# A change to a kernel

A Trainium2 kernel in raw Bass. Each change is traced through the code before it is run; then its result is given, and at the end why.

## The inputs

From the reference program:

~~~python
kernel_name = 'mk_flamingo_gated_d2_seqx_r4_f7d096'
~~~

The reference program's inputs, by name, type and shape:

~~~text
x: float32 [1, 2048, 256]
ctx_2048: float32 [1, 1601, 512]
mask_BxS2_if0: int32 [1, 1601]
mask_BxS2_ik0: int32 [1, 1601]
g_xattn: float32 [2]
g_ffn: float32 [2]
L0_xattn_W_in: float32 [256, 256]
L0_xattn_b_in: float32 [256]
L0_xattn_g_res: float32 [256]
L0_xattn_g_init: float32 [512]
L0_ffn_router_w: float32 [256, 8]
L0_ffn_router_b: float32 [8]
L0_ffn_w1: float32 [8, 256, 2048]
L0_ffn_w2: float32 [8, 1024, 256]
L1_xattn_b: float32 [1]
L1_ffn_rw1: float32 [256, 1024]
L1_ffn_rb1: float32 [1024]
L1_ffn_rw2: float32 [1024, 8]
L1_ffn_rb2: float32 [8]
L1_ffn_w1: float32 [8, 256, 1024]
L1_ffn_b1: float32 [8, 1024]
L1_ffn_w2: float32 [8, 1024, 256]
L1_ffn_b2: float32 [8, 256]
~~~

## The kernel

This version passes the check below. Parts that the changes do not touch are left out, as marked.

~~~python
from contextlib import ExitStack
import numpy as np
import concourse.bass as bass
from concourse import mybir
F32 = mybir.dt.float32
F32R = mybir.dt.float32r
I32 = mybir.dt.int32
U32 = mybir.dt.uint32
BF16 = mybir.dt.bfloat16
ALU = mybir.AluOpType
ACT = mybir.ActivationFunctionType
AX = mybir.AxisListType
P = 128
D = 256
T = 2048
NC = T // P
S2 = 1601
NK = 13
REM = S2 - 12 * P
E = 8
FF = 1024
NT0 = T // P + E - 1
NT1 = 2 * T // P + E - 1
EPS = 1e-5
MASKED = -1e30
BEYOND = -3e38
# ... lines 27 to 29 left out
C_N = 1346
SMN = 2960
# ... lines 32 to 55 left out
    def __init__(self, sem):
        self.sem, self.n = sem, 0
    def step(self, e, made):
        self.n += 1
        made.then_inc(self.sem, 1)
        e.wait_ge(self.sem, self.n)
def build(nc, cst, x, ctx_2048, plen, kmask, g_xattn, g_ffn, W_in, b_in, g_res, g_init, rw0, rb0, w01, w02,
          att_b, rw1, rb1, rw2, rb2, w11, w12, b12, out):
    es = ExitStack()
    with es:
        def sb(name, shape, dt=F32):
            return es.enter_context(nc.sbuf_tensor(name, shape, dt))[:, :]
        def sem(name):
            return es.enter_context(nc.semaphore(name))
        X = sb("X", [P, NC * D]).rearrange("p (c d) -> p c d", d=D)
        WS = [sb(f"WS{i}", [P, 6144]) for i in range(2)]
        KS = sb("KS", [P, E * NK * P], F32R).rearrange("p (h k) -> p h k", h=E)
        V = sb("V", [P, NK * D]).rearrange("p (c d) -> p c d", d=D)
        Z0 = sb("Z0", [P, 4096])
        Z1 = sb("Z1", [P, 4096])
        QS = [sb(f"QS{i}", [P, 2048], F32R).rearrange("p (h q) -> p h q", h=4) for i in range(2)]
        AK = [sb(f"AK{i}", [P, 1024], F32R).rearrange("p (h c) -> p h c", h=8) for i in range(2)]
        AU = [sb(f"AU{i}", [P, 512], F32R).rearrange("p (h c) -> p h c", h=4) for i in range(2)]
        MBH = sb("MBH", [P, 2 * NK], F32R)
        CT = sb("CT", [P, C_N])
        SM = sb("SM", [P, SMN])
        SI = sb("SI", [P, 128], I32)
        CK = Z1[:, 0:NK * D].rearrange("p (c d) -> p c d", d=D)
        PQ = es.enter_context(nc.psum_tensor("PQ", [P, 2048], F32))[:, :]
        PB = [PQ[:, 512 * i:512 * i + 512] for i in range(4)]
        PB += [es.enter_context(nc.psum_tensor(f"PB{i}", [P, 512], F32))[:, :] for i in range(4, 8)]
        def scratch(name, rows):
            return nc.dram_tensor(name, [rows, D], F32, kind="Internal").ap()
        dep_d, xs0, ys0, xs1, ys1 = (scratch(n, r) for n, r in (
            ("dep_d", NK * P), ("xs0", NT0 * P), ("ys0", NT0 * P), ("xs1", NT1 * P), ("ys1", NT1 * P)))
        at = [0]
        def sm(n):
            at[0] += n
            assert at[0] <= SMN, at[0]
            return SM[:, at[0] - n:at[0]]
        ident, ones = CT[:, C_ID:C_ID + P], CT[:, C_ONE:C_ONE + P]
        gates, tg, attb, gres = sm(4), sm(4), sm(1), sm(2)
        rw0s, rb0s, rb1s, rw2s, rb2s = sm(16), sm(8), sm(8), sm(64), sm(8)
        ssk, ssv, rs, mb = sm(NK), sm(NK), sm(NK), sm(NK)
        st6, mv, rst, rst2, nh = sm(NC * 6), sm(NC * 2), sm(NC), sm(NC), sm(16)
# ... lines 101 to 103 left out
        m1, m2, pr, tt, pos = sm(NC), sm(NC), sm(2 * NC), sm(NC), sm(2 * NC)
        cnt, nti, bi, bas = sm(E), sm(E), sm(E), sm(E)
        mxx, sc7 = sm(80), sm(280)
        plugi, posi, eidi, ntii, mski = SI[:, 0:16], SI[:, 16:48], SI[:, 48:88], SI[:, 88:96], SI[:, 96:109]
# ... lines 108 to 111 left out
        LOH = Z0[:, 2304:2304 + NK * P].rearrange("p (j q) -> p j q", q=P)
# ... lines 113 to 116 left out
        DR = [Z0[:, 1792 + 256 * i:2048 + 256 * i] for i in range(2)]
        zero = WS[1][:, 3072:5120]
        HIN = [WS[1][:, 256 * i:256 * i + 256] for i in range(4)]
        HT = [WS[1][:, 1024 + 256 * i:1280 + 256 * i] for i in range(4)]
        DG = [WS[1][:, 2048 + 256 * i:2304 + 256 * i] for i in range(4)]
        XN, XT = HIN, HT
        FXL = [Z0[:, 256 * i:256 * i + 256] for i in range(2)]
        FXT = [Z0[:, 512 + 256 * i:768 + 256 * i] for i in range(2)]
        FS = [Z0[:, 1024 + 512 * i:1536 + 512 * i] for i in range(4)]
        FY = [Z0[:, 3072 + 256 * i:3328 + 256 * i] for i in range(2)]
        FB = [Z0[:, 3584 + 256 * i:3840 + 256 * i] for i in range(2)]
        GR = [Z1[:, 256 * i:256 * i + 256] for i in range(8)]
        RW1 = Z0[:, 0:2048].rearrange("p (k n) -> p k n", k=2)
        QT = [Z0[:, 2048 + 128 * i:2176 + 128 * i] for i in range(2)]
        REC, OT = Z0[:, 2304:2816], Z0[:, 2816:3328]
        MP = [Z0[:, 3328 + 16 * i:3344 + 16 * i] for i in range(2)]
        MX = Z0[:, 3360:3364]
        PT = [Z1[:, 512 * i:512 * i + 512] for i in range(8)]
        PT += [WS[0][:, 2048 + 512 * i:2560 + 512 * i] for i in range(8)]
        ACC = [WS[i][:, 0:2048] for i in range(2)]
        PIECE = 402
        XR = [Z1[:, 256 * i:256 * i + 256] for i in range(4)]
        XG = [Z1[:, 1024 + 1024 * i:2048 + 1024 * i].rearrange("p (k q) -> p k q", k=2) for i in range(2)]
        HR = [Z1[:, 3072 + 512 * i:3584 + 512 * i] for i in range(2)]
        LT = Z0[0:8, 2048:2560]
# ... lines 142 to 147 left out
        d_sc = [[sem(f"d_sc{l}{i}") for i in range(4)] for l in range(2)]
        d_up = [[sem(f"d_up{l}{i}") for i in range(2)] for l in range(2)]
        d_down = [[sem(f"d_down{l}{i}") for i in range(2)] for l in range(2)]
        d_bias = [sem(f"d_bias{i}") for i in range(2)]
        d_xl = [[sem(f"d_xl{l}{i}") for i in range(2)] for l in range(2)]
        d_y = [[sem(f"d_y{l}{i}") for i in range(2)] for l in range(2)]
        d_gr = [[sem(f"d_gr{l}{i}") for i in range(8)] for l in range(2)]
        d_rw1, d_out = sem("d_rw1"), sem("d_out")
        v_pad, p_set, a_tg = sem("v_pad"), sem("p_set"), sem("a_tg")
        v_len, t_plg, v_loh, v_hst, v_cn, v_plug = (sem(n) for n in ("v_len", "t_plg", "v_loh", "v_hst", "v_cn", "v_plug"))
        a_ss, v_pw, p_pw = sem("a_ss"), sem("v_pw"), sem("p_pw")
        v_u, t_dep, v_dep, v_win = sem("v_u"), sem("t_dep"), sem("v_dep"), sem("v_win")
        v_hin, t_hin, a_ht, t_h, v_x1 = sem("v_hin"), sem("t_hin"), sem("a_ht"), sem("t_h"), sem("v_x1")
# ... lines 161 to 163 left out
        v_flag, t_flag, v_mbh, v_ka, t_ka = (sem(n) for n in ("v_flag", "t_flag", "v_mbh", "v_ka", "t_ka"))
        t_tr, a_tr, t_up, t_down, v_y = (
            [sem(f"{n}{l}") for l in range(2)] for n in ("t_tr", "a_tr", "t_up", "t_down", "v_y"))
        a_silu, v_h, a_h = sem("a_silu"), sem("v_h"), sem("a_h")
        v_x2, v_qn, p_q, t_q, a_q, t_pc, v_pc, v_m, t_m, a_m = (
            sem(n) for n in ("v_x2", "v_qn", "p_q", "t_q", "a_q", "t_pc", "v_pc", "v_m", "t_m", "a_m"))
        t_s, a_p, p_acc, t_v, v_rec, a_ot, v_ot, t_ot, v_x3 = (
            sem(n) for n in ("t_s", "a_p", "p_acc", "t_v", "v_rec", "a_ot", "v_ot", "t_ot", "v_x3"))
        t_xr, v_xr, v_xg, t_hr, a_hr, t_lm, v_lt, t_lt = (
            sem(n) for n in ("t_xr", "v_xr", "v_xg", "t_hr", "a_hr", "t_lm", "v_lt", "t_lt"))
        v_x4 = sem("v_x4")
        vc = Chain(sem("v_own"))
        pc = Chain(sem("p_own"))
        bank_of = {}
        def landed(i, slots):
            return 16 * (i // slots + 1)
        def val_done(n, kc, hh):
            before = 80 * n + 4 * kc + 4 * max(0, (kc - 1) // 2)
            return before + hh + (5 if kc and kc % 2 == 0 else 1)
        def acc_done(n, kc, hh):
            return 24 * n + 4 * (max(kc, 1) // 2) + hh + 1
        def on_pool(kc):
            return kc == 0 or kc % 2 == 1
        def interleaved(maxima, scores, values, attended, turned_out, into_x):
            side = iter(())
            for step in range(8 * NK + 1):
                n, kc = divmod(step, NK)
                if kc == 0:
                    side = maxima(n + 1) if n < 7 else iter(())
                    next(side, None)
                left = (5, 5, 6)[kc % 3] if kc < NK - 1 else 0
                if n < 8:
                    for hh in range(4):
                        scores(n, kc, hh)
                        if kc:
                            next(side, None)
                        if kc == 3 and hh == 1 and n:
                            into_x(n - 1)
                    for _ in range(left - (4 if kc else 0)):
                        next(side, None)
                if step:
                    m, j = divmod(step - 1, NK)
                    values(m, j)
                    if j == NK - 1:
                        attended(m)
                if kc == 2 and n and n < 8:
                    turned_out(n - 1)
            turned_out(7)
            into_x(7)
        block = es.enter_context(nc.Block())
        @block.tensor
        def _(e):
            def turned(ring, key, ins, done):
                b = ring["banks"][ring["n"] % len(ring["banks"])]
                ring["n"] += 1
                bank_of[key] = b
                if ring["free"].get(b):
                    e.wait_ge(*ring["free"][b])
                ring["free"][b] = done
                for i, v in enumerate(ins):
                    t = e.transpose(PB[b][:, i * P:i * P + P], v, ident)
                return t
# ... lines 226 to 246 left out
            for c in range(NC + 2):
                if c < NC:
# ... lines 249 to 254 left out
                    e.transpose(PB[4 + c % 2][:, 0:P], HIN[c % 4][:, 0:P], ident)
                    e.transpose(PB[4 + c % 2][:, P:2 * P], HIN[c % 4][:, P:2 * P], ident).then_inc(t_hin, 1)
                b = c - 1
                if 0 <= b < NC:
# ... lines 259 to 282 left out
            def ranks(l):
                n = E * NC * (1 + l)
                e.wait_ge(v_oh[l], 1)
                e.matmul(PB[4][:, 0:n], CT[:, C_U:C_U + P], OH[:, 0:n], start=True, stop=True)
                e.matmul(PB[5][:, 0:n], ones, OH[:, 0:n], start=True, stop=True).then_inc(t_rank[l], 1)
# ... lines 288 to 292 left out
            def experts(l, nt, ring, extra):
                up_n = 2 * FF if l == 0 else FF
                def turn_x(i):
                    e.wait_ge(d_xl[l][i % 2], landed(i, 2))
                    turned(ring, ("x", l, i), [FXL[i % 2][:, k * P:k * P + P] for k in range(2)],
                           (a_tr[l], ring["n"] + 1)).then_inc(t_tr[l], 1)
                    bank_of["xt", l, i] = ring["n"]
                def up(c):
                    i, n = divmod(c, 2)
                    w = WS[i % 2][:, 0:2 * up_n].rearrange("p (k n) -> p k n", k=2)
                    if n == 0:
                        e.wait_ge(a_tr[l], bank_of["xt", l, i])
                        e.wait_ge(d_up[l][i % 2], landed(i, 2))
                    if l == 0 and c >= 2:
                        e.wait_ge(v_h, c - 1)
                    if l == 1 and c >= 4:
                        e.wait_ge(a_h, c - 3)
                    for part in range(2 - l):
                        bank = PB[2 * (c % 2) + part] if l == 0 else PB[c % 4]
                        for j in range(4):
                            o = part * FF + (4 * n + j) * P
                            for k in range(2):
                                t = e.matmul(bank[:, j * P:j * P + P], w[:, k, o:o + P], FXT[i % 2][:, k * P:k * P + P],
                                             start=k == 0, stop=k == 1)
                        t.then_inc(t_up[l], 1)
                def down(c):
                    i, n = divmod(c, 2)
                    w = WS[i % 2][:, 4096:6144].rearrange("p (c n) -> p c n", c=8)
                    y = PB[6 + i % 2][:, 0:D]
                    e.wait_ge((v_h, a_h)[l], c + 1)
                    if n == 0:
                        e.wait_ge(d_down[l][i % 2], landed(i, 2))
                        if i >= 2:
                            e.wait_ge(v_y[l], i - 1)
                    for j in range(4):
                        t = e.matmul(y, FS[c % 4][:, j * P:j * P + P], w[:, 4 * n + j, :],
                                     start=n == 0 and j == 0, stop=n == 1 and j == 3)
                    t.then_inc(t_down[l], 1)
                turn_x(0)
                for c in range(2 * nt + 1):
                    if c < 2 * nt:
                        up(c)
                    if c % 2 == 0 and c // 2 + 1 < nt:
                        turn_x(c // 2 + 1)
                    if c >= 1:
                        down(c - 1)
                    extra(c)
            ring0 = {"banks": (4, 5), "n": 0, "free": {4: (v_flag, 3), 5: (v_flag, 3)}}
            def keys(c):
                if c % 2 == 0 and 1 <= c // 2 <= NK:
                    k = c // 2 - 1
                    e.wait_ge(v_ka, k + 1)
                    for f in range(2):
                        t = turned(ring0, ("k", k, f), [AK[k % 2][:, 4 * f + h, :].bitcast(F32) for h in range(4)],
                                   (a_tr[0], ring0["n"] + 1))
                        t.then_inc(t_tr[0], 1)
                        bank_of["kt", k, f] = ring0["n"]
            experts(0, NT0, ring0, keys)
            ring = {"banks": (4, 5, 3), "n": 0, "free": dict(ring0["free"])}
            def maxima(n):
                hf = n % 2
                q = QS[n % 2]
                def turn_q(t4):
                    j = 4 * n + t4
                    e.wait_ge(p_q, j + 1)
                    turned(ring, ("q", j), [AK[j % 2][:, h, :].bitcast(F32) for h in range(4)],
                           (a_q, j + 1)).then_inc(t_q, 1)
                def turn_m(t4):
                    j = 4 * n + t4
                    e.wait_ge(v_m, j + 1)
                    turned(ring, ("m", j), [AU[j % 2][:, h, :].bitcast(F32) for h in range(4)],
                           (a_m, j + 1)).then_inc(t_m, 1)
                turn_q(0)
                yield
                for t4 in range(4):
                    e.wait_ge(a_q, 4 * n + t4 + 1)
                    for i in range(16):
                        h, s = divmod(i, 4)
                        r = 16 * (4 * n + t4) + i
                        b = ring["banks"][ring["n"] % 3]
                        ring["n"] += 1
                        bank_of["pc", r] = b
                        if ring["free"].get(b):
                            e.wait_ge(*ring["free"][b])
                        ring["free"][b] = (v_pc, r + 1)
                        e.matmul(PB[b][:, 0:PIECE], q[:, h, t4 * P:t4 * P + P],
                                 KS[:, 4 * hf + h, s * PIECE:(s + 1) * PIECE], start=True,
                                 stop=True).then_inc(t_pc, 1)
                        if i == 6 and t4 < 3:
                            turn_q(t4 + 1)
                        if i == 8 and t4:
                            turn_m(t4 - 1)
                        yield
                turn_m(3)
            def scores(n, kc, hh):
                g = 52 * n + 4 * kc + hh
                if kc == 0 and hh == 0:
                    e.wait_ge(a_m, 4 * n + 4)
                if g >= 3:
                    e.wait_ge(a_p, g - 2)
                e.matmul(PB[g % 3], KS[:, 4 * (n % 2) + hh, kc * P:kc * P + P], QS[n % 2][:, hh, :],
                         start=True, stop=True).then_inc(t_s, 1)
            def summed(n, kc, start, stop, src):
                for hh in range(4):
                    e.matmul(PB[7][32 * hh:32 * hh + 32, :], ones[:, 0:32], src(hh), start=start, stop=stop,
                             tile_position=(0, 32 * hh)).then_inc(t_v, 1)
            def values(n, kc):
                hf = n % 2
                g = 52 * n + 4 * kc
                e.wait_ge(a_p, g + 4)
                if kc == 0 and n:
                    e.wait_ge(a_ot, n)
                for hh in range(4):
                    e.matmul(PB[6][32 * hh:32 * hh + 32, :], V[:, kc, (4 * hf + hh) * 32:(4 * hf + hh) * 32 + 32],
                             PT[(g + hh) % 16], start=kc == 0, stop=kc == NK - 1,
                             tile_position=(0, 32 * hh)).then_inc(t_v, 1)
                if not on_pool(kc):
                    if kc == 2 and n:
                        e.wait_ge(v_rec, n)
                    summed(n, kc, kc == 2, False, lambda hh: PT[(g + hh) % 16])
                if kc == NK - 1:
                    e.wait_ge(p_acc, acc_done(n, NK - 2, 3))
                    summed(n, kc, False, True, lambda hh: ACC[n % 2][:, 512 * hh:512 * hh + 512])
            def turned_out(n):
                e.wait_ge(v_ot, n + 1)
                turned(ring, ("o", n), [OT[:, j * P:j * P + P] for j in range(4)], (v_x3, n + 1)).then_inc(t_ot, 1)
            for _ in maxima(0):
                pass
            interleaved(maxima, scores, values, lambda n: None, turned_out, lambda n: None)
            def lm(g, f):
                m = 8 * g + f
                e.wait_ge(a_hr, m + 1)
                if f == 0 and g:
                    e.wait_ge(v_lt, g)
                e.matmul(PB[6][0:8, :], rw2s[:, 8 * f:8 * f + 8], HR[m % 2], start=f == 0, stop=f == 7).then_inc(t_lm, 1)
            for g in range(4):
# ... lines 429 to 433 left out
                for f in range(9):
                    if f < 8:
                        m = 8 * g + f
                        if f == 0:
                            e.wait_ge(v_xg, 4 * g + 4)
                        if m == 0:
                            e.wait_ge(d_rw1, 16)
                            e.wait_ge(a_p, 416)
                            e.wait_ge(v_rec, 8)
                            e.wait_ge(a_ot, 8)
                        if m >= 3:
                            e.wait_ge(a_hr, m - 2)
                        for k in range(2):
                            t = e.matmul(PB[m % 3], RW1[:, k, f * P:f * P + P], XG[g % 2][:, k, :], start=k == 0,
                                         stop=k == 1)
# ... lines 449 to 461 left out
        def _(e):
            def stats(c):
                vc.step(e, e.bn_stats(st6[:, 6 * c:6 * c + 6], X[:, c, :]))
                e.bn_aggr(mv[:, 2 * c:2 * c + 2], st6[:, 6 * c:6 * c + 6]).then_inc(vc.sem, 1)
                vc.n += 1
            def inv_std(a=0, b=NC):
                e.wait_ge(vc.sem, vc.n)
                e.tensor_scalar(rst[:, a:b], var[:, a:b], EPS, None, ALU.add).then_inc(v_pw, 1)
            e.memset(CK[:, 12, :], 0.0).then_inc(v_pad, 1)
            e.memset(V[:, 12, :], 0.0).then_inc(v_pad, 1)
# ... lines 472 to 512 left out
            def evac_dep(c):
                e.wait_ge(t_dep, c + 1)
                if c >= 2:
                    e.wait_ge(d_dep[c % 2], landed(c - 2, 2))
                e.tensor_tensor(DR[c % 2], PB[6 + c % 2][:, 0:D], bIB, ALU.add).then_inc(v_dep, 1)
# ... lines 518 to 561 left out
                def pick(k, m, done=None):
                    vc.step(e, e.tensor_reduce(m, l3, AX.X, ALU.max))
                    vc.step(e, e.tensor_tensor(a3, l3, m.unsqueeze(2).broadcast_to([P, NC, E]), ALU.is_lt))
                    vc.step(e, e.scalar_tensor_tensor(a3, a3, 100.0, iota, ALU.mult, ALU.add))
                    vc.step(e, e.tensor_reduce(tt, a3, AX.X, ALU.min))
                    vc.step(e, e.tensor_tensor(oh[:, k * NC:(k + 1) * NC, :], iota,
                                               tt.unsqueeze(2).broadcast_to([P, NC, E]), ALU.is_equal))
# ... lines 569 to 633 left out
            def experts(l, nt, extra):
                def gated(c):
                    h = FS[c % 4]
                    e.wait_ge(t_up[l], 2 * c + 2)
                    e.wait_ge(a_silu, c + 1)
                    e.tensor_tensor(h, h, PB[2 * (c % 2) + 1], ALU.mult).then_inc(v_h, 1)
                def out_row(i):
                    y = PB[6 + i % 2][:, 0:D]
                    e.wait_ge(t_down[l], 2 * i + 2)
                    if i >= 2:
                        e.wait_ge(d_y[l][i % 2], landed(i - 2, 2))
                    if l == 0:
                        e.tensor_copy(FY[i % 2], y).then_inc(v_y[l], 1)
                    else:
                        e.wait_ge(d_bias[i % 2], landed(i, 2))
                        e.tensor_tensor(FY[i % 2], y, FB[i % 2], ALU.add).then_inc(v_y[l], 1)
                for c in range(2 * nt + 1):
                    if c < 2 * nt and l == 0:
                        gated(c)
                    if c >= 2 and c % 2 == 0:
                        out_row((c - 2) // 2)
                    extra(c)
            def keys(c):
                if c % 2 == 1 and c // 2 < NK:
# ... lines 658 to 662 left out
                    if k >= 2:
                        e.wait_ge(t_tr[0], bank_of["kt", k - 2, 1])
                    e.tensor_copy(a[:, :, 0:32], k3).then_inc(vc.sem, 1)
                    vc.n += 1
                    e.tensor_copy(a[:, :, 32:64], k3)
                    for j, o in ((0, 96), (1, 98)):
                        e.tensor_copy(a[:, :, o:o + 1], MBH[:, j * NK + k:j * NK + k + 1].bitcast(F32)
                                      .unsqueeze(1).broadcast_to([P, E, 1]))
                    e.wait_ge(vc.sem, vc.n)
                    e.tensor_tensor(a[:, :, 64:96], k3, a[:, :, 0:32].bitcast(F32), ALU.subtract).then_inc(v_ka, 1)
            experts(0, NT0, keys)
            def added(g):
                for c in range(4 * g, 4 * g + 4):
                    e.wait_ge(d_gr[0][c % 8], landed(c, 8))
                    e.scalar_tensor_tensor(X[:, c, :], GR[c % 8], pr[:, c:c + 1], X[:, c, :], ALU.mult,
                                           ALU.add).then_inc(v_x2, 1)
                    e.wait_ge(v_x2, c + 1)
                    stats(c)
            def query_norms(a, b):
                e.tensor_scalar(rst2[:, a:b], rst[:, a:b], flag[:, 2:3], None, ALU.mult).then_inc(v_qn, 1)
            def split(j):
                au = AU[j % 2]
                mp = MP[j % 2].rearrange("p (h s) -> p h s", s=4)
                e.wait_ge(v_pc, 16 * j + 16)
                if j >= 2:
                    e.wait_ge(t_m, j - 1)
                e.tensor_reduce(MX, mp, AX.X, ALU.max)
                vc.step(e, e.tensor_reduce(au[:, :, 97:98], mp, AX.X, ALU.max))
                e.tensor_tensor(au[:, :, 99:100], MX.unsqueeze(2), au[:, :, 97:98].bitcast(F32),
                                ALU.subtract).then_inc(v_m, 1)
            def maxima(n):
                yield
                for t4 in range(4):
                    j = 4 * n + t4
                    for i in range(16):
                        r = 16 * j + i
                        e.wait_ge(t_pc, r + 1)
                        if i == 0 and j >= 2:
                            e.wait_ge(v_m, j - 1)
                        e.tensor_reduce(MP[j % 2][:, i:i + 1], PB[bank_of["pc", r]][:, 0:PIECE], AX.X,
                                        ALU.max).then_inc(v_pc, 1)
                        if i == 15:
                            split(j)
                        yield
            def attended(n):
                e.wait_ge(t_v, 80 * n + 80)
                e.reciprocal(REC, PB[7]).then_inc(v_rec, 1)
                e.wait_ge(v_rec, n + 1)
                e.wait_ge(a_ot, n + 1)
                e.tensor_tensor(OT, OT, REC, ALU.mult).then_inc(v_ot, 1)
            def into_x(n):
                qg, hf = divmod(n, 2)
                e.wait_ge(t_ot, n + 1)
                v = X[:, 4 * qg:4 * qg + 4, hf * P:hf * P + P]
                e.scalar_tensor_tensor(v, PB[bank_of["o", n]].rearrange("p (c d) -> p c d", c=4), tg[:, 1:2], v, ALU.mult,
                                       ALU.add).then_inc(v_x3, 1)
                if hf:
                    e.wait_ge(v_x3, n + 1)
                    for c in range(4 * qg, 4 * qg + 4):
                        stats(c)
            added(0)
            inv_std(0, 4)
            e.wait_ge(p_pw, 5)
            query_norms(0, 4)
            for i, _ in enumerate(maxima(0)):
                if i in (8, 20, 32):
                    added((i + 4) // 12)
            inv_std(4, NC)
            e.wait_ge(p_pw, 6)
            query_norms(4, NC)
            interleaved(maxima, lambda *a: None, lambda *a: None, attended, lambda n: None, into_x)
            inv_std()
            e.wait_ge(p_pw, 7)
            e.wait_ge(t_v, 640)
            for g in range(4):
                for t4 in range(4):
                    c = 4 * g + t4
# ... lines 740 to 746 left out
                    e.tensor_copy(XG[g % 2][:, :, t4 * P:t4 * P + P],
                                  PB[bank_of["xr", c]][:, 0:D].rearrange("p (k q) -> p k q", k=2)).then_inc(v_xg, 1)
                e.wait_ge(t_lm, 8 * g + 8)
                if g:
# ... lines 751 to 755 left out
            for c in range(NC):
                if c >= 4:
                    e.wait_ge(d_sc[1][c % 4], 2 * landed(c - 4, 4))
                e.tensor_scalar(XR[c % 4], X[:, c, :], mean[:, c:c + 1], rst[:, c:c + 1], ALU.subtract,
                                ALU.mult).then_inc(v_xs[1], 1)
            experts(1, NT1, lambda c: None)
            for c in range(NC):
                for k in range(2):
                    s = (2 * c + k) % 8
                    e.wait_ge(d_gr[1][s], landed(c, 4))
                    e.scalar_tensor_tensor(X[:, c, :], GR[s], pr[:, k * NC + c:k * NC + c + 1], X[:, c, :], ALU.mult,
                                           ALU.add).then_inc(v_x4, 1)
                    e.wait_ge(v_x4, 2 * c + k + 1)
        @block.scalar
        def _(e):
# ... lines 771 to 802 left out
            def experts(l, nt, extra):
                def turn_x(i):
                    e.wait_ge(t_tr[l], bank_of["xt", l, i])
                    if i >= 2:
                        e.wait_ge(t_up[l], (2 - l) * 2 * (i - 1))
                    e.activation(FXT[i % 2], PB[bank_of["x", l, i]][:, 0:D], ACT.Copy).then_inc(a_tr[l], 1)
                def gated(c):
                    i, n = divmod(c, 2)
                    e.wait_ge(t_up[l], 2 * c + 1 if l == 0 else c + 1)
                    if c >= 4:
                        e.wait_ge(t_down[l], c - 3)
                    if l == 0:
                        e.activation(FS[c % 4], PB[2 * (c % 2)], ACT.Silu).then_inc(a_silu, 1)
                    else:
                        for j in range(4):
                            o = 2 * FF + 4 * n + j
                            t = e.activation(FS[c % 4][:, j * P:j * P + P], PB[c % 4][:, j * P:j * P + P], ACT.Silu,
                                             bias=WS[i % 2][:, o:o + 1])
                        t.then_inc(a_h, 1)
                turn_x(0)
                for c in range(2 * nt + 1):
                    if c < 2 * nt:
                        gated(c)
                    if c % 2 == 0 and c // 2 + 1 < nt:
                        turn_x(c // 2 + 1)
                    extra(c)
            def keys(c):
                if c % 2 == 0 and 1 <= c // 2 <= NK:
                    k = c // 2 - 1
                    for f in range(2):
                        e.wait_ge(t_tr[0], bank_of["kt", k, f])
                        e.activation(KS[:, 4 * f:4 * f + 4, k * P:k * P + P],
                                     PB[bank_of["k", k, f]].rearrange("p (h k) -> p h k", h=4),
                                     ACT.Copy).then_inc(a_tr[0], 1)
            experts(0, NT0, keys)
            def maxima(n):
                q = QS[n % 2]
                def turn_q(t4):
                    j = 4 * n + t4
                    e.wait_ge(t_q, j + 1)
                    if n >= 2 and t4 == 0:
                        e.wait_ge(t_s, 52 * (n - 1))
                    e.activation(q[:, :, t4 * P:t4 * P + P], PB[bank_of["q", j]].rearrange("p (h k) -> p h k", h=4),
                                 ACT.Copy).then_inc(a_q, 1)
                def turn_m(t4):
                    j = 4 * n + t4
                    e.wait_ge(t_m, j + 1)
                    e.activation(q[96:128, :, t4 * P:t4 * P + P],
                                 PB[bank_of["m", j]][96:128, :].rearrange("p (h k) -> p h k", h=4),
                                 ACT.Copy).then_inc(a_m, 1)
                turn_q(0)
                yield
                for t4 in range(4):
                    for i in range(16):
                        if i == 6 and t4 < 3:
                            turn_q(t4 + 1)
                        if i == 8 and t4:
                            turn_m(t4 - 1)
                        yield
                turn_m(3)
            def scores(n, kc, hh):
                g = 52 * n + 4 * kc + hh
                e.wait_ge(t_s, g + 1)
                if g >= 16:
                    m, rest = divmod(g - 16, 52)
                    k, h = divmod(rest, 4)
                    e.wait_ge(t_v, val_done(m, k, h))
                    if on_pool(k):
                        e.wait_ge(p_acc, acc_done(m, k, h))
                else:
                    e.wait_ge(v_x2, NC)
                e.activation(PT[g % 16], PB[g % 3], ACT.Exp).then_inc(a_p, 1)
            def attended(n):
                e.wait_ge(t_v, 80 * n + 80)
                if n:
                    e.wait_ge(t_ot, n)
                e.activation(OT, PB[6], ACT.Copy).then_inc(a_ot, 1)
            for _ in maxima(0):
                pass
            interleaved(maxima, scores, lambda *a: None, attended, lambda n: None, lambda n: None)
            for m in range(32):
                f = m % 8
                e.wait_ge(t_hr, m + 1)
                if m >= 2:
# ... lines 887 to 892 left out
        def _(e):
# ... lines 894 to 903 left out
            for t in AK:
                e.memset(t[:, :, 97:98].bitcast(F32), -1.0).then_inc(p_set, 1)
                e.memset(t[:, :, 99:100].bitcast(F32), -1.0).then_inc(p_set, 1)
            def power(v, n):
                e.wait_ge(v_pw, n)
                e.tensor_tensor(v, v, nh[:, 0:v.shape[1]], ALU.pow).then_inc(p_pw, 1)
            power(rs, 1)
            power(rst, 2)
            power(rst2, 3)
            e.wait_ge(v_plug, 1)
            e.wait_ge(d_dep[0], landed(NK - 1, 2))
            e.wait_ge(d_dep[1], landed(NK - 2, 2))
            for c in range(NC):
                if c >= 4:
                    e.wait_ge(v_x1, c - 3)
                e.indirect_dma_start(DG[c % 4], None, dep_d, bass.IndirectOffsetOnAxis(
                    ap=plugi[:, c:c + 1].bitcast(U32), axis=0)).then_inc(d_dg[c % 4], 16)
            power(rst, 4)
            e.wait_ge(v_pos[0], 1)
            e.wait_ge(d_clear[0], 48)
            for c in range(NC):
                e.wait_ge(v_xs[0], c + 1)
                e.indirect_dma_start(xs0, bass.IndirectOffsetOnAxis(ap=posi[:, c:c + 1].bitcast(U32), axis=0),
                                     XN[c % 4], None).then_inc(d_sc[0][c % 4], 16)
            def fetched(g):
                for c in range(4 * g, 4 * g + 4):
                    if c >= 8:
                        e.wait_ge(v_x2, c - 7)
                    e.indirect_dma_start(GR[c % 8], None, ys0, bass.IndirectOffsetOnAxis(
                        ap=posi[:, c:c + 1].bitcast(U32), axis=0)).then_inc(d_gr[0][c % 8], 16)
            e.wait_ge(d_y[0][0], landed(NT0 - 1, 2))
            e.wait_ge(d_y[0][1], landed(NT0 - 2, 2))
            e.wait_ge(v_y[0], NT0)
            def queries(j):
                n, t4 = divmod(j, 4)
                qg, hf = divmod(n, 2)
                c = 4 * qg + t4
                a, qt = AK[j % 2], QT[j % 2]
                q3 = qt.rearrange("p (h d) -> p h d", h=4)
                e.wait_ge(v_qn, 2 if qg else 1)
                if j < 2:
                    e.wait_ge(t_tr[0], bank_of["kt", NK - 1, 1])
                    for o, v in ((96, 1.0), (97, 0.0), (98, 1.0), (99, 0.0)):
                        e.memset(a[:, 0:4, o:o + 1].bitcast(F32), v)
                else:
                    e.wait_ge(t_q, j - 1)
                pc.step(e, e.tensor_scalar(qt, X[:, c, hf * P:hf * P + P], mean[:, c:c + 1], rst2[:, c:c + 1],
                                           ALU.subtract, ALU.mult))
                e.tensor_copy(a[:, 0:4, 64:96], q3)
                pc.step(e, e.tensor_copy(a[:, 0:4, 0:32], q3))
                e.tensor_tensor(a[:, 0:4, 32:64], q3, a[:, 0:4, 0:32].bitcast(F32), ALU.subtract).then_inc(p_q, 1)
            fetched(0)
            fetched(1)
            power(rst[:, 0:4], 5)
            queries(0)
            queries(1)
            fetched(2)
            fetched(3)
            queries(2)
            queries(3)
            power(rst[:, 4:NC], 6)
            queries(4)
            queries(5)
            def maxima(n):
                yield
                for t4 in range(4):
                    for i in range(16):
                        if i == 2 and t4 == 0:
                            queries(4 * n + 2)
                        if i == 6 and t4 < 3 and 4 * n + t4 + 3 < 32:
                            queries(4 * n + t4 + 3)
                        yield
            def scores(n, kc, hh):
                if not on_pool(kc) or kc == 0:
                    return
                g = 52 * n + 4 * kc + hh
                acc = ACC[n % 2][:, 512 * hh:512 * hh + 512]
                e.wait_ge(a_p, g + 1)
                if kc == 1:
                    if n >= 2:
                        e.wait_ge(t_v, 80 * (n - 1))
                    e.tensor_tensor(acc, PT[(g - 4) % 16], PT[g % 16], ALU.add).then_inc(p_acc, 1)
                else:
                    e.wait_ge(p_acc, acc_done(n, kc - 2, hh))
                    e.tensor_tensor(acc, acc, PT[g % 16], ALU.add).then_inc(p_acc, 1)
            interleaved(maxima, scores, lambda *a: None, lambda n: None, lambda n: None, lambda n: None)
            power(rst, 7)
            e.wait_ge(v_pos[1], 1)
            e.wait_ge(d_clear[1], 80)
            for c in range(NC):
                e.wait_ge(v_xs[1], c + 1)
                for k in range(2):
                    j = k * NC + c
                    e.indirect_dma_start(xs1, bass.IndirectOffsetOnAxis(ap=posi[:, j:j + 1].bitcast(U32), axis=0),
                                         XR[c % 4], None).then_inc(d_sc[1][c % 4], 16)
            e.wait_ge(d_y[1][0], landed(NT1 - 1, 2))
            e.wait_ge(d_y[1][1], landed(NT1 - 2, 2))
            for c in range(NC):
                if c >= 4:
                    e.wait_ge(v_x4, 2 * (c - 4) + 2)
                for k in range(2):
                    s = (2 * c + k) % 8
                    j = k * NC + c
                    e.indirect_dma_start(GR[s], None, ys1, bass.IndirectOffsetOnAxis(
                        ap=posi[:, j:j + 1].bitcast(U32), axis=0)).then_inc(d_gr[1][s], 16)
        @block.sync
        def _(e):
# ... lines 1011 to 1028 left out
            def experts(l, nt, xs, ys, w_up, w_down):
                up_n = 4 * FF if l == 0 else 2 * FF + 8
                regs = {}
                def load_up(i):
                    if i >= 2:
                        e.wait_ge(t_up[l], (2 - l) * 2 * (i - 1))
                        if l == 1:
                            e.wait_ge(a_h, 2 * (i - 1))
                    regs[i] = e.value_load(eidi[0:1, i:i + 1], min_val=0, max_val=E - 1)
                    e.dma_start(WS[i % 2][:, 0:up_n], w_up[bass.ds(regs[i] * P, P), :]).then_inc(d_up[l][i % 2], 16)
                def load_down(i):
                    if i >= 2:
                        e.wait_ge(t_down[l], 2 * (i - 2) + 2)
                    e.dma_start(WS[i % 2][:, 4096:6144], w_down[bass.ds(regs[i] * P, P), :]).then_inc(d_down[l][i % 2], 16)
                    if l == 1:
                        if i >= 2:
                            e.wait_ge(v_y[l], i - 1)
                        e.dma_start(FB[i % 2], b12[bass.ds(regs[i], 1), :].partition_broadcast(P)
                                    ).then_inc(d_bias[i % 2], 16)
                def load_x(i):
                    if i >= 2:
                        e.wait_ge(t_tr[l], bank_of["xt", l, i - 2])
                    e.dma_start(FXL[i % 2], xs[i * P:(i + 1) * P, :]).then_inc(d_xl[l][i % 2], 16)
                for i in range(2):
                    load_x(i)
                    load_up(i)
                    load_down(i)
                load_x(2)
                for c in range(1, 2 * nt + 1):
                    i = c // 2
                    if c % 2:
                        if i + 2 < nt:
                            load_up(i + 2)
                        if i + 3 < nt:
                            load_x(i + 3)
                    else:
                        if i + 1 < nt:
                            load_down(i + 1)
                        e.wait_ge(v_y[l], i)
                        e.dma_start(ys[(i - 1) * P:i * P, :], FY[(i - 1) % 2]).then_inc(d_y[l][(i - 1) % 2], 16)
# ... lines 1069 to 1084 left out
def kernel(x, ctx_2048, mask_BxS2_if0, mask_BxS2_ik0, g_xattn, g_ffn, L0_xattn_W_in, L0_xattn_b_in, L0_xattn_g_res,
# ... lines 1086 to 1089 left out
    def arr(a, *shape):
        return np.ascontiguousarray(np.asarray(a).reshape(shape))
    def by_partition(a, n):
        a = np.asarray(a).reshape(-1)
        r = np.zeros(n * P, a.dtype)
        r[:a.size] = a
        return np.ascontiguousarray(r.reshape(n, P).T)
    def blocks(w, k):
        w = np.asarray(w)
        return np.ascontiguousarray(w.reshape(E, k, P, -1).transpose(0, 2, 1, 3).reshape(E * P, -1))
# ... lines 1100 to 1127 left out
    for name, a in ins.items():
        arrays["in_" + name] = a
        args[name] = nc.dram_tensor("in_" + name, a.shape, mybir.dt.from_np(a.dtype), kind="ExternalInput").ap()
    out = nc.dram_tensor("out_0", (T, D), F32, kind="ExternalOutput").ap()
# ... lines 1132 to 1135 left out
~~~

## The check

Each version is built for the chip and then run in the instruction-level simulator with its race detector on. The run must end, and the outputs must be finite and agree with the reference within bounds. A version can fail by a data race, a semaphore race, a deadlock, NaN or inf, wrong values, a read of memory that it has not written, or a refusal by the build. The simulator fills memory that was never written with NaN and refuses most reads of bytes that still belong to an earlier tile.

## Change 1, to the kernel above

~~~diff
--- before.py
+++ after.py
@@ -131,6 +131,8 @@
         REC, OT = Z0[:, 2304:2816], Z0[:, 2816:3328]
         MP = [Z0[:, 3328 + 16 * i:3344 + 16 * i] for i in range(2)]
         MX = Z0[:, 3360:3364]
+        RT = Z0[:, 3368:3384]
+        GR0 = [WS[1][:, 2048 + 256 * i:2304 + 256 * i] for i in range(NC)]
         PT = [Z1[:, 512 * i:512 * i + 512] for i in range(8)]
         PT += [WS[0][:, 2048 + 512 * i:2560 + 512 * i] for i in range(8)]
         ACC = [WS[i][:, 0:2048] for i in range(2)]
@@ -167,8 +169,8 @@
         a_silu, v_h, a_h = sem("a_silu"), sem("v_h"), sem("a_h")
         v_x2, v_qn, p_q, t_q, a_q, t_pc, v_pc, v_m, t_m, a_m = (
             sem(n) for n in ("v_x2", "v_qn", "p_q", "t_q", "a_q", "t_pc", "v_pc", "v_m", "t_m", "a_m"))
-        t_s, a_p, p_acc, t_v, v_rec, a_ot, v_ot, t_ot, v_x3 = (
-            sem(n) for n in ("t_s", "a_p", "p_acc", "t_v", "v_rec", "a_ot", "v_ot", "t_ot", "v_x3"))
+        t_s, a_p, p_acc, t_v, a_ot, a_rec, t_rec, v_rt, t_ot, v_ot, v_x3 = (
+            sem(n) for n in ("t_s", "a_p", "p_acc", "t_v", "a_ot", "a_rec", "t_rec", "v_rt", "t_ot", "v_ot", "v_x3"))
         t_xr, v_xr, v_xg, t_hr, a_hr, t_lm, v_lt, t_lt = (
             sem(n) for n in ("t_xr", "v_xr", "v_xg", "t_hr", "a_hr", "t_lm", "v_lt", "t_lt"))
         v_x4 = sem("v_x4")
@@ -197,7 +199,7 @@
                         scores(n, kc, hh)
                         if kc:
                             next(side, None)
-                        if kc == 3 and hh == 1 and n:
+                        if kc == 2 and hh == 1 and n:
                             into_x(n - 1)
                     for _ in range(left - (4 if kc else 0)):
                         next(side, None)
@@ -206,7 +208,7 @@
                     values(m, j)
                     if j == NK - 1:
                         attended(m)
-                if kc == 2 and n and n < 8:
+                if kc == 1 and n:
                     turned_out(n - 1)
             turned_out(7)
             into_x(7)
@@ -408,14 +410,18 @@
                              tile_position=(0, 32 * hh)).then_inc(t_v, 1)
                 if not on_pool(kc):
                     if kc == 2 and n:
-                        e.wait_ge(v_rec, n)
+                        e.wait_ge(v_rt, n)
                     summed(n, kc, kc == 2, False, lambda hh: PT[(g + hh) % 16])
                 if kc == NK - 1:
                     e.wait_ge(p_acc, acc_done(n, NK - 2, 3))
                     summed(n, kc, False, True, lambda hh: ACC[n % 2][:, 512 * hh:512 * hh + 512])
             def turned_out(n):
-                e.wait_ge(v_ot, n + 1)
-                turned(ring, ("o", n), [OT[:, j * P:j * P + P] for j in range(4)], (v_x3, n + 1)).then_inc(t_ot, 1)
+                e.wait_ge(a_rec, n + 1)
+                for j in range(4):
+                    t = e.transpose(PB[7][:, j * P:j * P + P], REC[:, j * P:j * P + P], ident)
+                t.then_inc(t_rec, 1)
+                e.wait_ge(a_ot, n + 1)
+                turned(ring, ("o", n), [OT[:, j * P:j * P + P] for j in range(4)], (v_ot, n + 1)).then_inc(t_ot, 1)
             for _ in maxima(0):
                 pass
             interleaved(maxima, scores, values, lambda n: None, turned_out, lambda n: None)
@@ -439,7 +445,7 @@
                         if m == 0:
                             e.wait_ge(d_rw1, 16)
                             e.wait_ge(a_p, 416)
-                            e.wait_ge(v_rec, 8)
+                            e.wait_ge(v_rt, 8)
                             e.wait_ge(a_ot, 8)
                         if m >= 3:
                             e.wait_ge(a_hr, m - 2)
@@ -671,13 +677,11 @@
                     e.wait_ge(vc.sem, vc.n)
                     e.tensor_tensor(a[:, :, 64:96], k3, a[:, :, 0:32].bitcast(F32), ALU.subtract).then_inc(v_ka, 1)
             experts(0, NT0, keys)
-            def added(g):
-                for c in range(4 * g, 4 * g + 4):
-                    e.wait_ge(d_gr[0][c % 8], landed(c, 8))
-                    e.scalar_tensor_tensor(X[:, c, :], GR[c % 8], pr[:, c:c + 1], X[:, c, :], ALU.mult,
-                                           ALU.add).then_inc(v_x2, 1)
-                    e.wait_ge(v_x2, c + 1)
-                    stats(c)
+            def added(c):
+                e.wait_ge(d_gr[0][c % 8], landed(c, 8))
+                e.scalar_tensor_tensor(X[:, c, :], GR0[c], pr[:, c:c + 1], X[:, c, :], ALU.mult, ALU.add).then_inc(v_x2, 1)
+                e.wait_ge(v_x2, c + 1)
+                stats(c)
             def query_norms(a, b):
                 e.tensor_scalar(rst2[:, a:b], rst[:, a:b], flag[:, 2:3], None, ALU.mult).then_inc(v_qn, 1)
             def split(j):
@@ -703,34 +707,42 @@
                                         ALU.max).then_inc(v_pc, 1)
                         if i == 15:
                             split(j)
+                        if n == 1:
+                            rest_of_x(16 * t4 + i)
                         yield
-            def attended(n):
-                e.wait_ge(t_v, 80 * n + 80)
-                e.reciprocal(REC, PB[7]).then_inc(v_rec, 1)
-                e.wait_ge(v_rec, n + 1)
-                e.wait_ge(a_ot, n + 1)
-                e.tensor_tensor(OT, OT, REC, ALU.mult).then_inc(v_ot, 1)
+            def rest_of_x(piece):
+                if piece % 2 == 0 and piece < 24:
+                    added(4 + piece // 2)
+                if piece == 24:
+                    inv_std(4, NC)
+                if piece == 36:
+                    e.wait_ge(p_pw, 6)
+                    query_norms(4, NC)
             def into_x(n):
                 qg, hf = divmod(n, 2)
+                e.wait_ge(t_rec, n + 1)
+                e.reciprocal(RT, PB[7].rearrange("p (g d) -> p g d", d=32)[:, :, 0]).then_inc(v_rt, 1)
                 e.wait_ge(t_ot, n + 1)
+                e.wait_ge(v_rt, n + 1)
+                e.tensor_tensor(OT.rearrange("p (g d) -> p g d", d=32),
+                                PB[bank_of["o", n]].rearrange("p (g d) -> p g d", d=32),
+                                RT.unsqueeze(2).broadcast_to([P, 16, 32]), ALU.mult).then_inc(v_ot, 1)
+                e.wait_ge(v_ot, n + 1)
                 v = X[:, 4 * qg:4 * qg + 4, hf * P:hf * P + P]
-                e.scalar_tensor_tensor(v, PB[bank_of["o", n]].rearrange("p (c d) -> p c d", c=4), tg[:, 1:2], v, ALU.mult,
+                e.scalar_tensor_tensor(v, OT.rearrange("p (c d) -> p c d", c=4), tg[:, 1:2], v, ALU.mult,
                                        ALU.add).then_inc(v_x3, 1)
                 if hf:
                     e.wait_ge(v_x3, n + 1)
                     for c in range(4 * qg, 4 * qg + 4):
                         stats(c)
-            added(0)
+            for c in range(4):
+                added(c)
             inv_std(0, 4)
             e.wait_ge(p_pw, 5)
             query_norms(0, 4)
-            for i, _ in enumerate(maxima(0)):
-                if i in (8, 20, 32):
-                    added((i + 4) // 12)
-            inv_std(4, NC)
-            e.wait_ge(p_pw, 6)
-            query_norms(4, NC)
-            interleaved(maxima, lambda *a: None, lambda *a: None, attended, lambda n: None, into_x)
+            for _ in maxima(0):
+                pass
+            interleaved(maxima, lambda *a: None, lambda *a: None, lambda n: None, lambda n: None, into_x)
             inv_std()
             e.wait_ge(p_pw, 7)
             e.wait_ge(t_v, 640)
@@ -869,14 +881,13 @@
                     e.wait_ge(t_v, val_done(m, k, h))
                     if on_pool(k):
                         e.wait_ge(p_acc, acc_done(m, k, h))
-                else:
-                    e.wait_ge(v_x2, NC)
                 e.activation(PT[g % 16], PB[g % 3], ACT.Exp).then_inc(a_p, 1)
             def attended(n):
                 e.wait_ge(t_v, 80 * n + 80)
                 if n:
-                    e.wait_ge(t_ot, n)
+                    e.wait_ge(v_x3, n)
                 e.activation(OT, PB[6], ACT.Copy).then_inc(a_ot, 1)
+                e.activation(REC, PB[7], ACT.Copy).then_inc(a_rec, 1)
             for _ in maxima(0):
                 pass
             interleaved(maxima, scores, lambda *a: None, attended, lambda n: None, lambda n: None)
@@ -927,9 +938,7 @@
                                      XN[c % 4], None).then_inc(d_sc[0][c % 4], 16)
             def fetched(g):
                 for c in range(4 * g, 4 * g + 4):
-                    if c >= 8:
-                        e.wait_ge(v_x2, c - 7)
-                    e.indirect_dma_start(GR[c % 8], None, ys0, bass.IndirectOffsetOnAxis(
+                    e.indirect_dma_start(GR0[c], None, ys0, bass.IndirectOffsetOnAxis(
                         ap=posi[:, c:c + 1].bitcast(U32), axis=0)).then_inc(d_gr[0][c % 8], 16)
             e.wait_ge(d_y[0][0], landed(NT0 - 1, 2))
             e.wait_ge(d_y[0][1], landed(NT0 - 2, 2))
@@ -953,25 +962,21 @@
                 pc.step(e, e.tensor_copy(a[:, 0:4, 0:32], q3))
                 e.tensor_tensor(a[:, 0:4, 32:64], q3, a[:, 0:4, 0:32].bitcast(F32), ALU.subtract).then_inc(p_q, 1)
             fetched(0)
-            fetched(1)
             power(rst[:, 0:4], 5)
             queries(0)
             queries(1)
-            fetched(2)
-            fetched(3)
-            queries(2)
-            queries(3)
-            power(rst[:, 4:NC], 6)
-            queries(4)
-            queries(5)
+            for g in range(1, 4):
+                fetched(g)
+            for j in range(2, 6):
+                queries(j)
             def maxima(n):
                 yield
                 for t4 in range(4):
                     for i in range(16):
-                        if i == 2 and t4 == 0:
-                            queries(4 * n + 2)
-                        if i == 6 and t4 < 3 and 4 * n + t4 + 3 < 32:
-                            queries(4 * n + t4 + 3)
+                        if n == 1 and t4 == 2 and i == 0:
+                            power(rst[:, 4:NC], 6)
+                        if i == 6 and 4 * n + t4 + 2 < 32:
+                            queries(4 * n + t4 + 2)
                         yield
             def scores(n, kc, hh):
                 if not on_pool(kc) or kc == 0:
~~~

### Trace

1. The diff in order.
 - New views: `RT` = Z0 columns 3368:3384; `GR0[i]` = WS[1] columns 2048+256i, sixteen slots.
 - Semaphores: `v_rec` goes; `a_rec`, `t_rec`, `v_rt` come.
 - `interleaved`: `into_x(n-1)` moves to kc 2, `turned_out(n-1)` to kc 1.
 - Tensor queue: `summed` waits on `v_rt`; `turned_out` also transposes `REC` into PB[7]; the ring's free entry becomes `(v_ot, n + 1)`.
 - Vector queue: `added` takes one c and reads `GR0[c]`; `rest_of_x` runs inside maxima(1); `into_x` does the reciprocal and scaling.
 - Scalar queue: `v_x2` wait dropped before Exp; `attended` waits on `v_x3` and copies PB[7] to `REC`.
 - Pool queue: `fetched` loses its `v_x2` wait and writes `GR0[c]`, still on `d_gr[0][c % 8]`; the fetches, queries and power are reordered.

2. `RT` and `GR0` space. MP holds Z0 3328:3360, MX 3360:3364, so RT at 3368:3384 is free of both; OT ends at 3328. GR0 spans WS[1] 2048..6143 (2048+256*15+256 = 6144), inside the 6144 columns; ACC[1] is 0:2048. Could a GR0 fetch overwrite expert weights still in use? Pool first waits `v_y[0], NT0`; each `v_y` follows `t_down`, and the last down follows every up product. That closes it. PT's upper half is in WS[0], and GR0 is in WS[1]. No allocation grows.

3. Dropped Exp wait. It protected Z1, where the old GR slots shared bytes with PT[0..7]. Layer 0's gather now lands in WS[1], so Z1 has no such reader. PT[8..15] in WS[0] is reached only after `t_s`, whose queries come after Pool's `v_y[0]` wait. The removal is consistent.

4. Attention output, n = 0. ACT's `attended(0)` waits for `t_v` 80, then copies PB[6] to OT and PB[7] to REC. PE, at n=1, kc=1, waits for `a_rec` 1, transposes REC into PB[7], increments `t_rec`, waits for `a_ot` 1 and transposes OT. DVE at kc=2, hh=1 waits for `t_rec` 1, reads PB[7] and increments `v_rt`. PE's next write to PB[7] is `summed` with kc 2, issued at kc 3, after `v_rt` 1. Is there a bank conflict? ACT has finished (`a_rec`) before PE writes, PE has finished (`t_rec`) before DVE reads, and DVE has finished (`v_rt`) before PE writes again. The chain has no gap.

5. Layout of the scaling. A transposed block j has columns 32*hh+d, so the flat column is 128j+32hh+d; groups of 32 give index 4j+hh, 16 of them, matching RT [P,16]. Sums are repeated over 32 partitions per head, so column 0 of each group suffices. The `tensor_tensor` has one PSUM input and one SBUF input, within the Trainium skill's PSUM page limit of one tensor input from PSUM for VectorE. RT is read after `v_rt`, OT after `v_ot`. ACT overwrites OT and REC for n only after `v_x3` n, which follows both transposes. The ring bank frees on `v_ot`, the increment of its sole reader. The tail n=7 runs `turned_out(7)` and `into_x(7)` after the loop; n=8 reaches only kc 0, so there is no double call.

6. Pool order: does `queries` deadlock? `queries(j)` waits for `t_q` j-1, meaning turn j-2. Pool issues 0..5 first; 5 needs turn 3, which maxima(0) supplies. At n=1, t4, i=6 Pool issues 4+t4+2 and needs turn 4+t4: for t4=0, j=6 needs turn 4, made at the start. PE at that place needs only j=5. At t4=2, j=8 needs `v_qn` 2, set on DVE at piece 36 (t4=2, i=4), after `p_pw` 6, which Pool gives at piece 32 from `v_pw` 6 at piece 24. At t4=3, j=9 needs turn 7, made at t4=2. The last, j=31, is at n=7, t4=1. No cycle appears.

7. The gather semaphores. Before, `if c >= 8: e.wait_ge(v_x2, c - 7)` separated gather c from gather c-8, since `v_x2` follows the wait on `d_gr`. That guard is gone, while the increment is still `d_gr[0][c % 8], 16` and the wait still `landed(c, 8)`: 16 for c<8, 32 for c>=8.
 - c=0 and c=8: `fetched(0)`, then `power(rst[:, 0:4], 5)` and `queries(0)`, which waits for `v_qn` 1. DVE gives that only after `added(0..3)`, so slots 0..3 were consumed before gather 8 is issued. This pair is ordered.
 - c=4 and c=12: `for g in range(1, 4): fetched(g)` issues 4..15 in one run with no wait between. Both gathers increment `d_gr[0][4]`. DVE's `added(4)` waits for 16.

8. Does anything else order gather 12 after `added(4)`? On Pool, `queries(0)` and `queries(1)` precede both gathers and say nothing about gather 4. DVE's `added(4)` runs at piece 0 of maxima(1), much later than the issue, and no Pool wait lies between the two gathers. Does the shared queue order them? The skill's DMA page says no: two DMAs through one engine are not ordered in completion, and two in flight on one semaphore let a wait pass before the earlier has landed, since the later one's engine increments fill the count. So the 16 can be made of some of gather 4's and some of gather 12's increments. The same holds for 5/13, 6/14 and 7/15. The sixteen separate GR0 slots remove the buffer conflict but not the shared count.

9. Consequence. The wait at c=4 can be met by different increments, and the read of GR0[4] would then be unordered with its DMA write too. The ambiguous semaphore comes first and exists on every schedule, since both gathers are outstanding with nothing between. Left-out lines (constants, routing, layer 1 loads) cannot insert a wait into the printed fetch loop.

10. Weighing: the attention output chain, the layouts and the Pool order close. The fault found is `d_gr[0][4..7]`, incremented by two unordered gathers while DVE waits for 16. The forecast is a semaphore race; a data race on GR0[4] is its secondary form.

Verdict before the run: it fails with a semaphore race (chance of passing: 8 in 100).

### Result

The version failed with a semaphore race.

~~~text
SemaphoreRace: DVE (I-7452) waits for semaphore $143 d_gr04 >= 16, which can be met by Pool (I-12041) (incremented it to 16) and also by Pool (I-12065) (incremented it to 32): on hardware the wait may pass after either.
~~~

## Trying a fix

Step 7 found this: `$143 d_gr04` is `d_gr[0][4]`; Pool's two increments, to 16 and to 32, are gathers 4 and 12, and DVE's wait is `added(4)`. Pool must see gather `c - 8` landed before issuing gather `c`; restoring the `v_x2` guard would deadlock the new order.

~~~diff
--- before.py
+++ after.py
@@ -939,4 +939,6 @@
             def fetched(g):
                 for c in range(4 * g, 4 * g + 4):
+                    if c >= 8:
+                        e.wait_ge(d_gr[0][c % 8], landed(c - 8, 8))
                     e.indirect_dma_start(GR0[c], None, ys0, bass.IndirectOffsetOnAxis(
                         ap=posi[:, c:c + 1].bitcast(U32), axis=0)).then_inc(d_gr[0][c % 8], 16)
~~~

For `c` from 8 to 15 Pool waits for 16, which only gather `c - 8` can supply, so the second 16 follows every increment that `added(c - 8)` counts. Pairs 4/12 to 7/15 close alike. The wait needs no DVE progress, so it adds no cycle, and no semaphore is added. The remaining risk is a second fault in the new attention output chain or query order, though both close when recounted. Chance of passing: 88 in 100.

The patched version passed the check.

The run confirms that waiting on `d_gr[0][c % 8]` before gather `c` cures the fault; it was not run on a chip. The waits at `c` 8 to 11 are redundant, because `v_qn` 1 already orders those pairs. What is given up is overlap: gather 12 can no longer be in flight with gather 4, nor 13 with 5, 14 with 6 or 15 with 7, and `queries(2)` is issued after those waits. Layer 1's gathers keep their `v_x4` guard and need no mending.

## Why change 1 failed

The deciding rule is the one in the Trainium skill's DMA page: completion increments of two DMAs in flight on one semaphore add up, and neither DMA is held behind the other. Before the change, `if c >= 8: e.wait_ge(v_x2, c - 7)` kept the pairs apart, since `v_x2` follows DVE's wait for the earlier gather. On a chip (not run), `GR0[4]` could be read before it has landed.

The trace in hindsight. The forecast was right, and steps 7 and 8 decided it. Recounted: 80 increments of `t_v` per n (52 + 24 + 4), query 31 at n=7, t4=1, and GR0 ending at column 6144 all hold. Step 3 is wrong in one detail that does not change its conclusion: the old `GR` slots were Z1 0:2048, which is PT[0..3], not PT[0..7]. The patched version keeps the new attention chain, the dropped Exp wait and the order of Pool's calls, and passes, so those closures stand in the simulator. The unordered read of step 9, called a data race in step 10, is the secondary form of the same fault; the message does not report it, and the patch removes its cause. Steps 7 and 8 rest on printed lines; the `v_pw` 6 of step 6 also counts increments made in left-out lines.

To carry over. When a change gives each DMA its own buffer and drops the wait that guarded slot reuse, check whether the completion semaphores are still shared modulo the old slot count. Where a wait counts only some of the DMAs that increment its semaphore, the others need another semaphore, or their increments must be ordered after that wait or after the increments that it counts. A wait for the full count of all of them may share one semaphore.
